# A change to a kernel

A Trainium2 kernel in raw Bass. Each change is traced through the code before it is run; then its result is given, and at the end why.

## The inputs

From the reference program:

~~~python
kernel_name = 'mk_gnn_preln_d4_gnn_r32_900d8f'
~~~

The reference program's inputs, by name, type and shape:

~~~text
x: float32 [256, 512]
src: int32 [4352]
dst: int32 [4352]
edge_weight: float32 [4352]
L0_gnn_W: float32 [512, 512]
L0_gnn_b: float32 [512]
L0_gnn_diffusion_weights: float32 [4]
L1_gnn_Ws: float32 [8, 512, 64]
L1_gnn_Wb: float32 [8, 64]
L1_gnn_a_w: float32 [8, 128]
L1_gnn_a_b: float32 [8]
L2_gnn_W_l: float32 [512, 512]
L2_gnn_b_l: float32 [512]
L2_gnn_W_r: float32 [512, 512]
L2_gnn_gamma: float32 [512]
L2_gnn_beta: float32 [512]
L3_gnn_weight: float32 [512, 512]
~~~

## The kernel

This version passes the check below. Parts that the changes do not touch are left out, as marked.

~~~python
from contextlib import ExitStack
import concourse.bass as bass
from concourse import mybir
ALU = mybir.AluOpType
ACT = mybir.ActivationFunctionType
F32 = mybir.dt.float32
BF16 = mybir.dt.bfloat16
F32R = mybir.dt.float32r
I32 = mybir.dt.int32
P = 128
EPS = 1e-5
SLOPE = 0.2
STEEP = 4.0
NO_EDGE = -1e30
FLOOR = -1e29
TINY = 1e-30
def gnn_program(nc: bass.Bass, x, edges, edge_w, w0, ws, wl_T, wr_T, w3_T, rows, cols, out):
    N, D = x.shape
    E = edge_w.shape[0] * edge_w.shape[1]
    H, DP = 8, 64
    NT = N // P
    KT = D // P
    ET = E // P
    PAIRS = ET // 2
    CHUNKS = [(0, 1), (1, 4), (4, 9), (9, 14), (14, PAIRS)]
    HP = H // 2
    HALF = H // 2
    ZB = 4
    PIECES = [(0, 0, D, 6), (1, 0, D // 2, 7), (1, D // 2, D, 0)]
    CGB = 0
    with ExitStack() as ctx:
        def sb(name, shape, dt=F32):
            return ctx.enter_context(nc.sbuf_tensor(name, shape, dt))
        sems = {}
        def sem(name):
            sems[name] = ctx.enter_context(nc.semaphore(name))
            return sems[name]
# ... lines 38 to 54 left out
        wr_s = ws_s
        w_part = [sb(f"w_{part}", [P, KT, D], F32R) for part in ("high", "low")]
        xT_part = [sb(f"xT_{part}", [P, KT, N], F32R) for part in ("high", "low")]
        THREE = ((0, 0), (0, 1), (1, 0))
        rows_s = sb("rows_s", [P, rows.shape[1]])
# ... lines 60 to 63 left out
        ab_b = rows_s[:, 2 * D + 4:2 * D + 4 + H]
        beta_b = rows_s[:, 2 * D + 4 + H:3 * D + 4 + H]
        a_b = rows_s[:, 3 * D + 4 + H:5 * D + 4 + H].rearrange("p (j n) -> p j n", j=2)
        ident = sb("ident", [P, P])
        eye = sb("eye", [P, NT, N])
        probs = sb("probs", [P, H, NT, N])
        eye_w = {i: probs[:, i - 1] for i in (1, 2)}
        eps_s = sb("eps_s", [P, 1])
        warm = sb("warm", [P, 1])
        prod = [sb("prod", [P, KT, D])[:, :, :], probs[:, 4:8].rearrange("p h t n -> p h (t n)")]
        prod_b = [hs[1][:, j, :] for j in range(2)]
        v_s = sb("v_s", [P, KT + 1, 2, H])
        v_part = [sb(f"v_{part}", [P, KT, 2 * H], F32R) for part in ("high", "low")]
        ident_r = sb("ident_r", [16, 16], F32R)
        wx = sb("wx", [P, NT, H, DP])
        cnt = sb("cnt", [P, NT, N])
        cnt_T = sb("cnt_T", [P, NT, N])
        sym = probs[:, 2]
        poly = [probs[:, 3], wx[:].rearrange("p t h d -> p (t h d)")[:, 0:NT * N].rearrange("p (t n) -> p t n", t=NT), probs[:, 3]]
        cnt_mean = eye
        mask = sb("mask", [P, NT, N])
        weighted_T = cnt_T
        rsum = sb("rsum", [P, NT])
        dinv = sb("dinv", [P, NT])
        dinv_w3 = sb("dinv_w3", [P, NT])
        rsum_w0 = sb("rsum_w0", [P, NT])
        deg = sb("deg", [P, NT])
        deg1 = sb("deg1", [P, NT])
        rdeg = sb("rdeg", [P, NT])
        sum0 = sb("sum0", [P, NT])
        nmean0 = sb("nmean0", [P, NT])
        sq0 = sb("sq0", [P, NT])
        bst = sb("bst", [P, 4, NT, 6])
        bmv = sb("bmv", [P, 4, NT, 2])
        sd = sb("sd", [P, 4, NT])
        rs = sb("rs", [P, 4, NT])
        nmr = sb("nmr", [P, 4, NT])
        hwb = agg2T[:].rearrange("p (t j) n -> p t (j n)", t=NT)
        tu = sb("tu", [P, NT, 2, H])
        tuT = [sb(f"tuT_{part}", [16, N], F32R) for part in ("high", "low")]
        zmax = sb("zmax", [P, NT, H])
        top = sb("top", [P, NT, H])
        smax = sb("smax", [P, NT, H])
        shift = sb("shift", [P, NT, H])
        t4 = sb("t4", [P, NT, H])
        z_s, term = ([buf[:, i].rearrange("p (t n) -> p t n", t=NT) for i in range(ZB)] for buf in (prod[0], w0_s))
        den = sb("den", [P, NT, H])
        rden = sb("rden", [P, NT, H])
        r_s = probs[:, 0:2].rearrange("p h t n -> p (h t) n")
        y_s = probs[:, 2:4].rearrange("p h t n -> p (h t) n")
        bn6 = sb("bn6", [P, KT, 6])
        bn2 = sb("bn2", [P, KT, 2])
        bn_sd = sb("bn_sd", [P, KT])
        bn_rs = sb("bn_rs", [P, KT])
        bn_sc = sb("bn_sc", [P, KT])
        bank = [ctx.enter_context(nc.psum_tensor(f"bank{i}", [P, 512], F32)) for i in range(8)]
        def halves(b):
            return bank[b][:, :].rearrange("p (a n) -> p a n", a=2)
        MIX = 4
        BY_DVE = (3, 5, 7)
        TB = (3, 6, 7)
        for name in ("ld_edges", "ld_ew", "ld_x0", "ld_x1", "ld_w0", "ld_ws", "ld_wl", "ld_wr",
                     "ld_w3", "ld_rows", "ld_cols", "node_ids", "ident_ok", "eye_ok", "eye_w_ok", "x2_beta", "identr_ok", "prod_ok", "zero_ok",
                     "edges_ok", "ew_ok", "hot_ok", "srcw0_ok", "counted", "srcw1_ok", "srcw2_ok",
                     "counts_pe", "cnt_dve", "cnt_act", "cntT_pe", "cntT_ok", "sym_ok", "dinv_ok", "rsum_ok", "y2s_ok",
                     "poly0_ok", "prod1_pe", "poly1_ok", "prod2_pe", "poly2_ok",
                     "mask_ok", "rdeg_ok", "rdegb_pe", "cntmean_ok",
                     "h0T_pe", "h0T_act", "h0T_act2", "hw_pe", "hwb_ok", "mix_pe", "mixrelu_ok", "sum0_ok", "nmean0_ok", "sq0_ok", "rs0_ok",
                     "v_ok", "vb_ok", "h1T_pe", "h1T_hi", "h1T_lo", "ws_hi", "ws_lo", "wr_hi", "wr_lo", "w3_hi", "w3_lo", "l2r_pe", "v_hi", "v_lo", "tu_pe", "tu_ok", "tuT_pe", "tuT_ok", "tuT_lo",
                     "ub_pe", "zmax_ok", "top_ok", "smax_ok", "shift_ok", "wx_pe", "wx_ok",
                     "relu4_ok", "t4_ok", "leaky_ok", "exp_ok", "term_ok", "termT_pe", "probs_act", "probs_dve", "att_pe", "scaled_ok", "x2_ok",
                     "h2T_pe", "h2T_hi", "h2T_lo", "agg2_pe", "agg2_act", "agg2_dve", "l2_pe", "relu_ok", "bn_ok", "bnsd_ok",
                     "bnaff_ok", "y_ok", "yT_pe", "weighed_pe", "wT_ok",
                     "agg3_pe", "agg3_hi", "agg3_lo", "l3_pe", "x_ok", "warm_ok", "stored", "dve_own", "act_own", "pool_own"):
            sem(name)
        for layer in range(4):
            for name in ("mv", "sd", "nmr", "h_act", "h_dve"):
                sem(f"ln{layer}_{name}")
        S = sems
        block = ctx.enter_context(nc.Block())
        @block.sync
        def _(sp):
# ... lines 146 to 149 left out
            sp.dma_start(w0_s[:], w0.rearrange("(k p) n -> p k n", p=P)).then_inc(S["ld_w0"], 16)
            sp.dma_start(rows_s[:], rows.broadcast_to([P, rows.shape[1]])).then_inc(S["ld_rows"], 16)
            sp.dma_start(cols_s[:], cols).then_inc(S["ld_cols"], 16)
            for dst, src, name in ((ws_s, ws, "ld_ws"), (wl_s, wl_T, "ld_wl"), (w3_s, w3_T, "ld_w3"), (wr_s, wr_T, "ld_wr")):
                if name == "ld_wr":
                    sp.wait_ge(S["ws_lo"], 1)
                sp.dma_start(dst[:], src.rearrange("(k p) n -> p k n", p=P)).then_inc(S[name], 16)
            for i, (t, a, b, _) in enumerate(PIECES):
# ... lines 158 to 161 left out
        def _(pool):
            nc.gpsimd.memset(eps_s[:], EPS).then_inc(S["zero_ok"], 1)
            nc.gpsimd.iota(node_id[:], pattern=[[1, N], [0, 2]], base=0, channel_multiplier=0,
                           allow_small_or_imprecise_dtypes=True).then_inc(S["node_ids"], 1)
            nc.gpsimd.memset(ident[:], 0.0).then_inc(S["pool_own"], 1)
            nc.gpsimd.memset(eye[:], 0.0).then_inc(S["pool_own"], 1)
            pool.wait_ge(S["pool_own"], 2)
            pool.wait_ge(S["ld_ew"], 16)
            nc.gpsimd.tensor_copy(ew_part[:, 0, :], ew[:]).then_inc(S["ew_ok"], 1)
            pool.wait_ge(S["ew_ok"], 1)
            nc.gpsimd.tensor_tensor(ew_rest[:, 0, :], ew[:], ew_part[:, 0, :], ALU.subtract).then_inc(S["pool_own"], 1)
            pool.wait_ge(S["pool_own"], 3)
            nc.gpsimd.tensor_copy(ew_part[:, 1, :], ew_rest[:, 0, :]).then_inc(S["ew_ok"], 1)
            pool.wait_ge(S["ew_ok"], 2)
            nc.gpsimd.tensor_tensor(ew_lo32[:], ew_rest[:, 0, :], ew_part[:, 1, :], ALU.subtract).then_inc(S["ew_ok"], 1)
            pool.wait_ge(S["ew_ok"], 3)
            nc.gpsimd.affine_select(out=ident[:], in_=ident[:], compare_op=ALU.not_equal, fill=1.0, base=0,
# ... lines 179 to 183 left out
            def middle_part(c):
                a, b = CHUNKS[c]
                pool.wait_ge(S["hot_ok"], 2 * c + 2)
                nc.gpsimd.tensor_tensor(
                    src_w[1][:, a:b], src_hot[:, a:b],
                    ew_part[:, 1, 2 * a:2 * b].rearrange("p (g i) -> p g i", i=2).unsqueeze(2).broadcast_to([P, b - a, N, 2]),
                    ALU.mult).then_inc(S["srcw1_ok"], 1)
                pool.wait_ge(S["srcw1_ok"], c + 1)
            def score_products(j):
                nc.gpsimd.tensor_tensor(prod[j], ws_s[:], a_b[:, j].unsqueeze(1).broadcast_to([P, KT, D]), ALU.mult
                                        ).then_inc(S["prod_ok"], 1)
                pool.wait_ge(S["prod_ok"], 2 * j + 1)
                nc.gpsimd.tensor_tensor(prod_b[j], wb_b, a_b[:, j], ALU.mult).then_inc(S["prod_ok"], 1)
                pool.wait_ge(S["prod_ok"], 2 * j + 2)
            for c in range(3):
# ... lines 199 to 203 left out
            def low_weights(raw, high_ok, low_ok):
                pool.wait_ge(S[high_ok], 1)
                nc.gpsimd.tensor_tensor(w_part[1][:], raw[:], w_part[0][:].bitcast(F32), ALU.subtract).then_inc(S[low_ok], 1)
                pool.wait_ge(S[low_ok], 1)
            low_weights(ws_s, "ws_hi", "ws_lo")
            middle_part(3)
            middle_part(4)
            for h in range(H):
                pool.wait_ge(S["relu4_ok"], h + 1)
                nc.gpsimd.tensor_tensor(term[h % ZB], term[h % ZB], z_s[h % ZB], ALU.add).then_inc(S["leaky_ok"], 1)
                pool.wait_ge(S["leaky_ok"], h + 1)
            low_weights(wr_s, "wr_hi", "wr_lo")
            for t, name in enumerate(("ln2_h_act", "ln2_h_dve")):
                pool.wait_ge(S[name], 1)
                if t:
                    pool.wait_ge(S["x2_beta"], t)
                nc.gpsimd.tensor_tensor(xs[2][:, t, :], xs[2][:, t, :], beta_b, ALU.add).then_inc(S["x2_beta"], 1)
            low_weights(w3_s, "w3_hi", "w3_lo")
        @block.scalar
        def _(act):
            def layernorm_act(layer):
                act.wait_ge(S[f"ln{layer}_mv"], NT)
                nc.scalar.activation(sd[:, layer, :], bmv[:, layer, :, 1], ACT.Sqrt, bias=eps_s[:, 0:1]).then_inc(S[f"ln{layer}_sd"], 1)
                act.wait_ge(S[f"ln{layer}_nmr"], 1)
                nc.scalar.activation(hs[layer][:, 0, :], xs[layer][:, 0, :], ACT.Relu, bias=nmr[:, layer, 0:1],
                                     scale=rs[:, layer, 0:1]).then_inc(S[f"ln{layer}_h_act"], 1)
            def weight_low(c):
                a, b = CHUNKS[c]
                act.wait_ge(S["hot_ok"], 2 * c + 2)
                for g in range(a, b):
                    for i in range(2):
                        last = nc.scalar.activation(src_w[2][:, g, :, i], src_hot[:, g, :, i], ACT.Copy,
                                                    scale=ew_lo32[:, 2 * g + i:2 * g + i + 1])
                last.then_inc(S["srcw2_ok"], 1)
# ... lines 238 to 257 left out
            for j in range(2):
                act.wait_ge(S["h0T_pe"], j + 1)
                nc.scalar.copy(h0T[:, 2 * j:2 * j + 2, :], halves(4 + j)).then_inc(S["h0T_act"], 1)
            act.wait_ge(S["counts_pe"], 2)
            nc.scalar.copy(cnt[:, 1, :], bank[1][:, 0:N]).then_inc(S["cnt_act"], 1)
            act.wait_ge(S["ld_rows"], 16)
            act.wait_ge(S["eye_ok"], 1)
# ... lines 265 to 268 left out
            act.wait_ge(S["ld_ws"], 16)
            nc.scalar.copy(w_part[0][:], ws_s[:]).then_inc(S["ws_hi"], 1)
            weight_low(4)
            act.wait_ge(S["dinv_ok"], 1)
            for t in range(NT):
                act.wait_ge(S["mix_pe"], t + 1)
                nc.scalar.activation(xs[1][:, t, :], bank[MIX + t][:], ACT.Relu, scale=dinv[:, t:t + 1]).then_inc(S["mixrelu_ok"], 1)
            layernorm_act(1)
            for j in range(2):
                act.wait_ge(S["h1T_pe"], j + 1)
                nc.scalar.copy(xT_part[0][:, 2 * j:2 * j + 2, :], halves(4 + j)).then_inc(S["h1T_hi"], 1)
            nc.scalar.activation(warm[:], eps_s[:], ACT.Exp).then_inc(S["warm_ok"], 1)
            act.wait_ge(S["tuT_pe"], 1)
            nc.scalar.copy(tuT[0][:], bank[3][0:16, 0:N]).then_inc(S["tuT_ok"], 1)
            def steep_side(h):
                act.wait_ge(S["zmax_ok"], NT * h + NT)
                if h >= ZB:
                    act.wait_ge(S["termT_pe"], h - ZB + 1)
                for dt in range(NT):
                    last = nc.scalar.activation(term[h % ZB][:, dt, :], z_s[h % ZB][:, dt, :], ACT.Relu, bias=t4[:, dt, h:h + 1],
                                                scale=STEEP)
                last.then_inc(S["relu4_ok"], 1)
            def exponentials(h):
                act.wait_ge(S["leaky_ok"], h + 1)
                act.wait_ge(S["shift_ok"], h // 2 + 1)
                for dt in range(NT):
                    last = nc.scalar.activation(term[h % ZB][:, dt, :], term[h % ZB][:, dt, :], ACT.Exp, bias=shift[:, dt, h:h + 1],
                                                scale=SLOPE)
                last.then_inc(S["exp_ok"], 1)
            def sources_first(h):
                act.wait_ge(S["termT_pe"], h + 1)
                nc.scalar.copy(probs[:, h], halves(TB[h % len(TB)])).then_inc(S["probs_act"], 1)
            act.wait_ge(S["t4_ok"], 1)
            steep_side(0)
# ... lines 303 to 311 left out
            act.wait_ge(S["wx_pe"], NT)
            nc.scalar.copy(w_part[0][:], wr_s[:]).then_inc(S["wr_hi"], 1)
            layernorm_act(2)
            for j in range(2):
                act.wait_ge(S["h2T_pe"], j + 1)
                nc.scalar.copy(xT_part[0][:, 2 * j:2 * j + 2, :], halves(4 + j)).then_inc(S["h2T_hi"], 1)
            act.wait_ge(S["agg2_pe"], 1)
            nc.scalar.copy(agg2T[:, 0:2, :], halves(0)).then_inc(S["agg2_act"], 1)
            act.wait_ge(S["ld_w3"], 16)
            act.wait_ge(S["l2r_pe"], 1)
            nc.scalar.copy(w_part[0][:], w3_s[:]).then_inc(S["w3_hi"], 1)
            for m in range(KT):
                act.wait_ge(S["l2_pe"], m + 1)
                nc.scalar.activation(r_s[:, m, :], bank[4 + m][:, 0:N], ACT.Relu,
                                     bias=cols_s[:, CGB + m:CGB + m + 1]).then_inc(S["relu_ok"], 1)
                act.wait_ge(S["bn_ok"], m + 1)
                nc.scalar.activation(bn_sd[:, m:m + 1], bn2[:, m, 1:2], ACT.Sqrt, bias=eps_s[:, 0:1]).then_inc(S["bnsd_ok"], 1)
            layernorm_act(3)
            act.wait_ge(S["weighed_pe"], 1)
            nc.scalar.copy(weighted_T[:], halves(2)).then_inc(S["wT_ok"], 1)
            for j in range(2):
                act.wait_ge(S["agg3_pe"], j + 1)
                nc.scalar.copy(xT_part[0][:, 2 * j:2 * j + 2, :], halves(4 + j)).then_inc(S["agg3_hi"], 1)
        @block.vector
        def _(dve):
            own = [0]
            def then(ins):
                own[0] += 1
                ins.then_inc(S["dve_own"], 1)
                dve.wait_ge(S["dve_own"], own[0])
            def layernorm_stats(layer, ready):
                for t in range(NT):
                    ready(t)
                    then(nc.vector.bn_stats(bst[:, layer, t, :], xs[layer][:, t, :]))
                    nc.vector.bn_aggr(bmv[:, layer, t, :], bst[:, layer, t, :]).then_inc(S[f"ln{layer}_mv"], 1)
            def layernorm_apply(layer):
                dve.wait_ge(S[f"ln{layer}_sd"], 1)
                then(nc.vector.reciprocal(rs[:, layer, :], sd[:, layer, :]))
                nc.vector.scalar_tensor_tensor(out=nmr[:, layer, :], in0=bmv[:, layer, :, 0], scalar=-1.0, in1=rs[:, layer, :],
                                               op0=ALU.mult, op1=ALU.mult).then_inc(S[f"ln{layer}_nmr"], 1)
                dve.wait_ge(S[f"ln{layer}_nmr"], 1)
                then(nc.vector.tensor_scalar(hs[layer][:, 1, :], xs[layer][:, 1, :], rs[:, layer, 1:2], nmr[:, layer, 1:2],
                                             ALU.mult, ALU.add))
                nc.vector.tensor_scalar(hs[layer][:, 1, :], hs[layer][:, 1, :], 0.0, None, ALU.max).then_inc(S[f"ln{layer}_h_dve"], 1)
            def one_hot(hot, which, c):
                a, b = CHUNKS[c]
                idx = edges_bf[:, which, 2 * a:2 * b].rearrange("p (g i) -> p g i", i=2)
                nc.vector.tensor_tensor(hot[:, a:b], idx.unsqueeze(2).broadcast_to([P, b - a, N, 2]),
                                        node_id[:].unsqueeze(1).broadcast_to([P, b - a, N, 2]), ALU.is_equal).then_inc(S["hot_ok"], 1)
            def weight_high(c):
                a, b = CHUNKS[c]
                if c + 1 < len(CHUNKS):
                    dve.wait_ge(S["counted"], c + 1)
                else:
                    dve.wait_ge(S["counts_pe"], NT)
                dve.wait_ge(S["srcw1_ok"], c + 1)
                dve.wait_ge(S["srcw2_ok"], c + 1)
                part = ew_part[:, 0, 2 * a:2 * b].rearrange("p (g i) -> p g i", i=2)
                nc.vector.tensor_tensor(src_w[0][:, a:b], src_hot[:, a:b], part.unsqueeze(2).broadcast_to([P, b - a, N, 2]),
                                        ALU.mult).then_inc(S["srcw0_ok"], 1)
            dve.wait_ge(S["ld_edges"], 16)
            then(nc.vector.tensor_copy(edges_bf[:], edges_i[:]))
            dve.wait_ge(S["node_ids"], 1)
            for c in range(len(CHUNKS)):
                one_hot(dst_hot, 1, c)
                one_hot(src_hot, 0, c)
                if c == 2:
                    dve.wait_ge(S["ln0_sd"], 1)
                    then(nc.vector.reciprocal(rs[:, 0, :], sd[:, 0, :]))
                    nc.vector.tensor_tensor(nmr[:, 0, :], nmean0[:], rs[:, 0, :], ALU.mult).then_inc(S["ln0_nmr"], 1)
            dve.wait_ge(S["ew_ok"], 1)
            weight_high(0)
            weight_high(1)
            def score_vectors(j):
                dve.wait_ge(S["prod_ok"], 2 * j + 2)
                nc.vector.tensor_reduce(v_s[:, 0:KT, j, :], prod[j].rearrange("p k (h d) -> p k h d", d=DP),
                                        mybir.AxisListType.X, ALU.add).then_inc(S["v_ok"], 1)
                nc.vector.tensor_reduce(v_s[:, KT, j, :], prod_b[j].rearrange("p (h d) -> p h d", d=DP),
                                        mybir.AxisListType.X, ALU.add).then_inc(S["v_ok"], 1)
            dve.wait_ge(S["counts_pe"], 1)
            nc.vector.tensor_copy(cnt[:, 0, :], bank[0][:, 0:N]).then_inc(S["cnt_dve"], 1)
            dve.wait_ge(S["cntT_pe"], 1)
            dve.wait_ge(S["cnt_dve"], 1)
            dve.wait_ge(S["cnt_act"], 1)
            dve.wait_ge(S["eye_ok"], 1)
            for t in range(NT):
                nc.vector.tensor_tensor(sym[:, t, :], cnt[:, t, :], halves(3)[:, t, :], ALU.add).then_inc(S["cntT_ok"], 1)
            for t in range(NT):
                dve.wait_ge(S["cntT_ok"], t + 1)
                nc.vector.scalar_tensor_tensor(out=sym[:, t, :], in0=sym[:, t, :], scalar=1.0, in1=eye[:, t, :], op0=ALU.min,
                                               op1=ALU.add, accum_out=rsum[:, t:t + 1]).then_inc(S["sym_ok"], 1)
            dve.wait_ge(S["sym_ok"], NT)
            dve.wait_ge(S["ld_rows"], 16)
# ... lines 405 to 410 left out
            for t in range(NT):
                nc.vector.scalar_tensor_tensor(out=poly[0][:, t, :], in0=sym[:, t, :], scalar=dinv_w3[:, t:t + 1], in1=eye_w[2][:, t, :],
                                               op0=ALU.mult, op1=ALU.add).then_inc(S["poly0_ok"], 1)
            nc.vector.tensor_scalar(rsum_w0[:], rsum[:], dw_b[:, 0:1], None, ALU.mult).then_inc(S["y2s_ok"], 1)
            for t in range(NT):
                nc.vector.tensor_scalar(cnt_T[:, t, :], halves(3)[:, t, :], 1.0, 0.0, ALU.mult, ALU.add,
                                        accum_out=deg[:, t:t + 1]).then_inc(S["cntT_ok"], 1)
            dve.wait_ge(S["cntT_ok"], 2 * NT)
            then(nc.vector.tensor_scalar(deg1[:], deg[:], 1.0, None, ALU.max))
            nc.vector.reciprocal(rdeg[:], deg1[:]).then_inc(S["rdeg_ok"], 1)
            dve.wait_ge(S["prod1_pe"], 1)
            dve.wait_ge(S["eye_w_ok"], 2)
            for t in range(NT):
                nc.vector.scalar_tensor_tensor(out=poly[1][:, t, :], in0=halves(4)[:, t, :], scalar=dinv[:, t:t + 1], in1=eye_w[1][:, t, :],
                                               op0=ALU.mult, op1=ALU.add).then_inc(S["poly1_ok"], 1)
            score_vectors(0)
            dve.wait_ge(S["prod2_pe"], 1)
            dve.wait_ge(S["y2s_ok"], 1)
            for t in range(NT):
                nc.vector.scalar_tensor_tensor(out=poly[2][:, t, :], in0=eye[:, t, :], scalar=rsum_w0[:, t:t + 1], in1=halves(5)[:, t, :],
                                               op0=ALU.mult, op1=ALU.add).then_inc(S["poly2_ok"], 1)
            dve.wait_ge(S["hw_pe"], 1)
            nc.vector.tensor_tensor(hwb[:, 0, :], bank[6][:], b0_b, ALU.add).then_inc(S["hwb_ok"], 1)
            dve.wait_ge(S["hw_pe"], 2)
            nc.vector.tensor_tensor(hwb[:, 1, :], bank[7][:], b0_b, ALU.add).then_inc(S["hwb_ok"], 1)
            score_vectors(1)
            dve.wait_ge(S["v_ok"], 4)
            nc.vector.tensor_tensor(v_s[:, KT, 0, :], v_s[:, KT, 0, :], ab_b, ALU.add).then_inc(S["vb_ok"], 1)
            v_f = v_s[:, 0:KT].rearrange("p k j h -> p k (j h)")
            nc.vector.tensor_copy(v_part[0][:], v_f).then_inc(S["v_hi"], 1)
            def residual_0(t):
                dve.wait_ge(S["mixrelu_ok"], t + 1)
                then(nc.vector.tensor_tensor(xs[1][:, t, :], xs[1][:, t, :], xs[0][:, t, :], ALU.add))
            layernorm_stats(1, residual_0)
            dve.wait_ge(S["v_hi"], 1)
            nc.vector.tensor_tensor(v_part[1][:], v_f, v_part[0][:].bitcast(F32), ALU.subtract).then_inc(S["v_lo"], 1)
            layernorm_apply(1)
            weight_high(2)
            for j in range(2):
                dve.wait_ge(S["h1T_hi"], j + 1)
                nc.vector.tensor_tensor(xT_part[1][:, 2 * j:2 * j + 2, :], halves(4 + j), xT_part[0][:, 2 * j:2 * j + 2, :].bitcast(F32),
                                        ALU.subtract).then_inc(S["h1T_lo"], 1)
            weight_high(3)
            dve.wait_ge(S["tu_pe"], 1)
            dve.wait_ge(S["vb_ok"], 1)
            nc.vector.tensor_tensor(tu[:].rearrange("p t j h -> p t (j h)"), bank[3][:, 0:32].rearrange("p (t c) -> p t c", t=NT),
                                    v_s[:, KT].rearrange("p j h -> p (j h)").unsqueeze(1).broadcast_to([P, NT, 2 * H]),
                                    ALU.add).then_inc(S["tu_ok"], 1)
            dve.wait_ge(S["cntT_ok"], 2 * NT)
            nc.vector.tensor_scalar(mask[:], cnt_T[:], 0.0, NO_EDGE, ALU.is_equal, ALU.mult).then_inc(S["mask_ok"], 1)
            dve.wait_ge(S["rdegb_pe"], 1)
            dve.wait_ge(S["eye_w_ok"], 2)
            dve.wait_ge(S["poly2_ok"], NT)
            nc.vector.tensor_tensor(cnt_mean[:], cnt[:], bank[1][:, 0:N].unsqueeze(1).broadcast_to([P, NT, N]), ALU.mult
                                    ).then_inc(S["cntmean_ok"], 1)
            dve.wait_ge(S["ident_ok"], 1)
            nc.vector.tensor_copy(ident_r[:], ident[0:16, 0:16]).then_inc(S["identr_ok"], 1)
            dve.wait_ge(S["tu_ok"], 1)
            nc.vector.tensor_scalar(t4[:], tu[:, :, 0, :], STEEP, None, ALU.mult).then_inc(S["t4_ok"], 1)
            dve.wait_ge(S["tuT_ok"], 1)
            nc.vector.tensor_tensor(tuT[1][:], bank[3][0:16, 0:N], tuT[0][:].bitcast(F32), ALU.subtract).then_inc(S["tuT_lo"], 1)
            def masked_source(h, dt):
                if dt == 0 and h % 2 == 0:
                    dve.wait_ge(S["ub_pe"], h // 2 + 1)
                if dt == 0 and h >= ZB:
                    dve.wait_ge(S["leaky_ok"], h - ZB + 1)
                nc.vector.tensor_tensor_reduce(
                    out=z_s[h % ZB][:, dt, :], in0=halves(4 + h // 2 % 2)[:, h % 2, :], in1=mask[:, dt, :], scale=1.0, scalar=FLOOR,
                    op0=ALU.add, op1=ALU.max, accum_out=zmax[:, dt, h:h + 1]).then_inc(S["zmax_ok"], 1)
            def shifts(g, between=lambda i: None):
                hh = slice(2 * g, 2 * g + 2)
                t_v = tu[:, :, 0, hh]
                dve.wait_ge(S["zmax_ok"], 4 * g + 4)
                nc.vector.tensor_tensor(top[:, :, hh], t_v, zmax[:, :, hh], ALU.add).then_inc(S["top_ok"], 1)
                between(0)
                dve.wait_ge(S["top_ok"], g + 1)
                nc.vector.scalar_tensor_tensor(out=smax[:, :, hh], in0=top[:, :, hh], scalar=SLOPE, in1=top[:, :, hh],
                                               op0=ALU.mult, op1=ALU.max).then_inc(S["smax_ok"], 1)
                between(1)
                dve.wait_ge(S["smax_ok"], g + 1)
                nc.vector.scalar_tensor_tensor(out=shift[:, :, hh], in0=t_v, scalar=SLOPE, in1=smax[:, :, hh],
                                               op0=ALU.mult, op1=ALU.subtract).then_inc(S["shift_ok"], 1)
            def times_counts(h, dt):
                if dt == 0:
                    dve.wait_ge(S["exp_ok"], h + 1)
                nc.vector.tensor_tensor_reduce(
                    out=term[h % ZB][:, dt, :], in0=term[h % ZB][:, dt, :], in1=cnt_T[:, dt, :], scale=1.0, scalar=0.0,
                    op0=ALU.mult, op1=ALU.add, accum_out=den[:, dt, h:h + 1]).then_inc(S["term_ok"], 1)
            def project_1_out(t):
                dve.wait_ge(S["wx_pe"], t + 1)
                nc.vector.tensor_tensor(wx[:, t].rearrange("p h d -> p (h d)"), bank[6 + t][:], wb_b, ALU.add).then_inc(S["wx_ok"], 1)
            def attention_out(half):
                hh = slice(HALF * half, HALF * half + HALF)
# ... lines 504 to 507 left out
                for dt in range(NT):
                    dve.wait_ge(S["att_pe"], NT * half + dt + 1)
                    nc.vector.tensor_tensor(
                        xs[2][:, dt, cols_h].rearrange("p (h d) -> p h d", d=DP), bank[dt][:, cols_h].rearrange("p (h d) -> p h d", d=DP),
                        rden[:, dt, hh].unsqueeze(2).broadcast_to([P, HALF, DP]), ALU.mult).then_inc(S["scaled_ok"], 1)
                for dt in range(NT):
                    dve.wait_ge(S["scaled_ok"], NT * half + dt + 1)
# ... lines 515 to 526 left out
            def sources_first(h):
                dve.wait_ge(S["termT_pe"], h + 1)
                nc.vector.tensor_copy(probs[:, h], halves(TB[h % len(TB)])).then_inc(S["probs_dve"], 1)
# ... lines 530 to 541 left out
                if h == 5:
                    attention_out(0)
            sources_first(H - 1)
            attention_out(1)
            layernorm_stats(2, lambda t: dve.wait_ge(S["x2_ok"], NT + t + 1))
            layernorm_apply(2)
            for j in range(2):
                dve.wait_ge(S["h2T_hi"], j + 1)
                nc.vector.tensor_tensor(xT_part[1][:, 2 * j:2 * j + 2, :], halves(4 + j), xT_part[0][:, 2 * j:2 * j + 2, :].bitcast(F32),
                                        ALU.subtract).then_inc(S["h2T_lo"], 1)
            dve.wait_ge(S["agg2_pe"], 2)
            nc.vector.tensor_copy(agg2T[:, 2:4, :], halves(1)).then_inc(S["agg2_dve"], 1)
            for m in range(KT):
                dve.wait_ge(S["relu_ok"], m + 1)
                then(nc.vector.bn_stats(bn6[:, m, :], r_s[:, m, :]))
                nc.vector.bn_aggr(bn2[:, m, :], bn6[:, m, :]).then_inc(S["bn_ok"], 1)
                dve.wait_ge(S["bnsd_ok"], m + 1)
                one = slice(m, m + 1)
                then(nc.vector.reciprocal(bn_rs[:, one], bn_sd[:, one]))
                then(nc.vector.tensor_tensor(bn_sc[:, one], bn_rs[:, one], cols_s[:, CGB + KT + m:CGB + KT + m + 1], ALU.mult))
                nc.vector.tensor_scalar(y_s[:, m, :], r_s[:, m, :], bn2[:, m, 0:1], bn_sc[:, one], ALU.subtract, ALU.mult
                                        ).then_inc(S["y_ok"], 1)
            def residual_2(t):
                dve.wait_ge(S["yT_pe"], t + 1)
                dve.wait_ge(S["x2_beta"], NT)
                then(nc.vector.tensor_tensor(xs[3][:, t, :], bank[t][:], xs[2][:, t, :], ALU.add))
            layernorm_stats(3, residual_2)
            layernorm_apply(3)
            for j in range(2):
                dve.wait_ge(S["agg3_hi"], j + 1)
                nc.vector.tensor_tensor(xT_part[1][:, 2 * j:2 * j + 2, :], halves(4 + j), xT_part[0][:, 2 * j:2 * j + 2, :].bitcast(F32),
                                        ALU.subtract).then_inc(S["agg3_lo"], 1)
            for i, (t, a, b, out_bank) in enumerate(PIECES):
                dve.wait_ge(S["l3_pe"], i + 1)
                nc.vector.tensor_tensor(xs[4][:, t, a:b], bank[out_bank][:, a:b], xs[3][:, t, a:b], ALU.add).then_inc(S["x_ok"], 1)
        @block.tensor
        def _(pe):
            def project_1(t, a, b):
                for k in range(a, b):
                    for i, (x_part, part) in enumerate(THREE):
                        last = nc.tensor.matmul(bank[6 + t][:], xT_part[x_part][:, k, t * P:(t + 1) * P], w_part[part][:, k, :],
                                                start=(k + i == 0), stop=(k == KT - 1 and i == 2))
                if b == KT:
                    last.then_inc(S["wx_pe"], 1)
            def count_edges(c):
                pe.wait_ge(S["hot_ok"], 2 * c + 2)
                for g in range(*CHUNKS[c]):
                    for i in range(2):
                        for half in range(NT):
                            last = nc.tensor.matmul(bank[half][:, 0:N], src_hot[:, g, half * P:(half + 1) * P, i],
                                                    dst_hot[:, g, :, i], start=(g + i == 0), stop=(g == PAIRS - 1 and i == 1))
                            if g == PAIRS - 1 and i == 1:
                                last.then_inc(S["counts_pe"], 1)
                            elif g == CHUNKS[c][1] - 1 and i == 1 and half == NT - 1:
                                last.then_inc(S["counted"], 1)
            def weigh_edges(a, b):
                for e in range(a, b):
                    for c, (first, _) in enumerate(CHUNKS):
                        if e == a and 2 * CHUNKS[c][1] > a and 2 * first <= a or e == 2 * first:
                            for part in range(3):
                                pe.wait_ge(S[f"srcw{part}_ok"], c + 1)
                    for half in range(NT):
                        for part in range(3):
# ... lines 605 to 609 left out
            def transpose_h(layer, name):
                for t in range(NT):
                    pe.wait_ge(S[f"ln{layer}_" + ("h_act", "h_dve")[t]], 1)
                    for k in range(KT):
                        last = nc.tensor.transpose(halves(4 + k // 2)[:, k % 2, t * P:(t + 1) * P],
                                                   hs[layer][:, t, k * P:(k + 1) * P], ident[:])
                        if t == NT - 1 and k % 2:
                            last.then_inc(S[name], 1)
            def project_0(t, a, b):
                for k in range(a, b):
                    last = nc.tensor.matmul(bank[6 + t][:], h0T[:, k, t * P:(t + 1) * P], w0_s[:, k, :], start=(k == 0), stop=(k == KT - 1))
                if b == KT:
                    last.then_inc(S["hw_pe"], 1)
            def row_of(bank_ap, col_of):
                for t in range(NT):
                    last = nc.tensor.matmul(bank_ap[:, t * P:(t + 1) * P], col_of(t).broadcast_to([P, P]), ident[:], start=True, stop=True)
                return last
            def sym_times(mat, out_halves):
                for m in range(NT):
                    for k in range(NT):
                        last = nc.tensor.matmul(out_halves[:, m, :], sym[:, k, m * P:(m + 1) * P], mat[:, k, :], start=(k == 0), stop=(k == NT - 1))
                return last
            def aggregate_T(layer, mat, banks, name):
                for k in range(KT):
                    for t in range(NT):
                        last = nc.tensor.matmul(halves(banks[k // 2])[:, k % 2, :], hs[layer][:, t, k * P:(k + 1) * P], mat[:, t, :],
                                                start=(t == 0), stop=(t == NT - 1))
                    if k % 2:
                        last.then_inc(S[name], 1)
# ... lines 639 to 656 left out
            pe.wait_ge(S["rdeg_ok"], 1)
            row_of(bank[1], lambda t: rdeg[:, t:t + 1]).then_inc(S["rdegb_pe"], 1)
            project_0(1, 0, 2)
            pe.wait_ge(S["poly1_ok"], NT)
# ... lines 661 to 663 left out
            for t in range(NT):
                for k in range(NT):
                    if t == 0:
                        pe.wait_ge(S["hwb_ok"], k + 1)
                    last = nc.tensor.matmul(bank[MIX + t][:], poly[2][:, k, t * P:(t + 1) * P], hwb[:, k, :], start=(k == 0), stop=(k == NT - 1))
                last.then_inc(S["mix_pe"], 1)
            weigh_edges(0, 8)
            transpose_h(1, "h1T_pe")
            weigh_edges(8, 10)
            pe.wait_ge(S["h1T_hi"], 2)
            pe.wait_ge(S["h1T_lo"], 2)
            pe.wait_ge(S["v_lo"], 1)
            for t in range(NT):
                for k in range(KT):
                    for i, (x_part, part) in enumerate(THREE):
                        last = nc.tensor.matmul(bank[3][:, 16 * t:16 * t + 16], xT_part[x_part][:, k, t * P:(t + 1) * P], v_part[part][:, k],
                                                start=(k + i == 0), stop=(k == KT - 1 and i == 2))
            last.then_inc(S["tu_pe"], 1)
            pe.wait_ge(S["ws_hi"], 1)
            pe.wait_ge(S["ws_lo"], 1)
            project_1(0, 0, 1)
            pe.wait_ge(S["tu_ok"], 1)
            for t in range(NT):
                last = nc.tensor.transpose(bank[3][0:16, t * P:(t + 1) * P], tu[:, t].rearrange("p j h -> p (j h)"), ident[:])
            last.then_inc(S["tuT_pe"], 1)
            project_1(0, 1, 2)
            pe.wait_ge(S["tuT_lo"], 1)
            pe.wait_ge(S["identr_ok"], 1)
            def source_rows(g):
                for r in range(2):
                    row = H + 2 * g + r
                    for part in range(2):
                        last = nc.tensor.matmul(halves(4 + g % 2)[:, r, :], ident_r[:, row:row + 1].broadcast_to([16, P]), tuT[part][:],
                                                start=(part == 0), stop=(part == 1))
                last.then_inc(S["ub_pe"], 1)
            source_rows(0)
            source_rows(1)
            def wait_probs(h):
                if h in BY_DVE:
                    pe.wait_ge(S["probs_dve"], sum(i <= h for i in BY_DVE))
                else:
                    pe.wait_ge(S["probs_act"], sum(i <= h for i in range(H) if i not in BY_DVE))
            def transpose_terms(h):
                pe.wait_ge(S["term_ok"], NT * h + NT)
                if h >= len(TB):
                    wait_probs(h - len(TB))
                elif h:
                    pe.wait_ge(S["wx_ok"], h)
                for dt in range(NT):
                    for st in range(NT):
                        last = nc.tensor.transpose(halves(TB[h % len(TB)])[:, st, dt * P:(dt + 1) * P], term[h % ZB][:, dt, st * P:(st + 1) * P],
                                                   ident[:])
                last.then_inc(S["termT_pe"], 1)
            def attend(h):
                wait_probs(h)
                for dt in range(NT):
                    for st in range(NT):
                        last = nc.tensor.matmul(bank[dt][:, h * DP:(h + 1) * DP], probs[:, h, st, dt * P:(dt + 1) * P],
                                                wx[:, st, h, :], start=(st == 0), stop=(st == NT - 1))
                    if h % HALF == HALF - 1:
                        last.then_inc(S["att_pe"], 1)
            project_1(0, 2, KT)
            pe.wait_ge(S["zmax_ok"], 4)
            source_rows(2)
            project_1(1, 0, 2)
            pe.wait_ge(S["zmax_ok"], 8)
            source_rows(3)
            project_1(1, 2, 3)
            transpose_terms(0)
            project_1(1, 3, KT)
            transpose_terms(1)
            weigh_edges(10, 12)
            pe.wait_ge(S["wx_ok"], NT)
            pe.wait_ge(S["cntmean_ok"], 1)
# ... lines 738 to 747 left out
            pe.wait_ge(S["h2T_lo"], 2)
            pe.wait_ge(S["wr_hi"], 1)
            pe.wait_ge(S["wr_lo"], 1)
            for m in range(KT):
                for k in range(KT):
                    for i, (x_part, part) in enumerate(THREE):
                        last = nc.tensor.matmul(bank[4 + m][:, 0:N], w_part[part][:, k, m * P:(m + 1) * P], xT_part[x_part][:, k, :],
                                                start=(k + i == 0), stop=False)
            last.then_inc(S["l2r_pe"], 1)
            pe.wait_ge(S["agg2_act"], 1)
            pe.wait_ge(S["agg2_dve"], 1)
# ... lines 759 to 774 left out
            aggregate_T(3, weighted_T, (4, 5), "agg3_pe")
            pe.wait_ge(S["w3_hi"], 1)
            pe.wait_ge(S["w3_lo"], 1)
            for t, a, b, out_bank in PIECES:
                for k in range(KT):
# ... lines 780 to 786 left out
def kernel(x, src, dst, edge_weight, L0_gnn_W, L0_gnn_b, L0_gnn_diffusion_weights, L1_gnn_Ws, L1_gnn_Wb, L1_gnn_a_w,
# ... lines 788 to 791 left out
    def a(v):
        return np.asarray(v)
# ... lines 794 to 811 left out
    ins = [nc.dram_tensor(k, v.shape, mybir.dt.from_np(v.dtype), kind="ExternalInput").ap() for k, v in arrays.items()]
    out = nc.dram_tensor("out", x.shape, F32, kind="ExternalOutput").ap()
# ... lines 814 to 817 left out
~~~

## The check

Each version is built for the chip and then run in the instruction-level simulator with its race detector on. The run must end, and the outputs must be finite and agree with the reference within bounds. A version can fail by a data race, a semaphore race, a deadlock, NaN or inf, wrong values, a read of memory that it has not written, or a refusal by the build. The simulator fills memory that was never written with NaN and refuses most reads of bytes that still belong to an earlier tile.

## Change 1, to the kernel above

~~~diff
--- before.py
+++ after.py
@@ -73,7 +73,8 @@
         prod = [sb("prod", [P, KT, D])[:, :, :], probs[:, 4:8].rearrange("p h t n -> p h (t n)")]
         prod_b = [hs[1][:, j, :] for j in range(2)]
         v_s = sb("v_s", [P, KT + 1, 2, H])
-        v_part = [sb(f"v_{part}", [P, KT, 2 * H], F32R) for part in ("high", "low")]
+        v_part = [sb(f"v_{part}", [P, KT + 1, 2 * H], F32R) for part in ("high", "low")]
+        ones_r = sb("ones_r", [1, N], F32R)
         ident_r = sb("ident_r", [16, 16], F32R)
         wx = sb("wx", [P, NT, H, DP])
         cnt = sb("cnt", [P, NT, N])
@@ -119,6 +120,7 @@
         bank = [ctx.enter_context(nc.psum_tensor(f"bank{i}", [P, 512], F32)) for i in range(8)]
         def halves(b):
             return bank[b][:, :].rearrange("p (a n) -> p a n", a=2)
+        TU = 0
         MIX = 4
         BY_DVE = (3, 5, 7)
         TB = (3, 6, 7)
@@ -129,7 +131,7 @@
                      "poly0_ok", "prod1_pe", "poly1_ok", "prod2_pe", "poly2_ok",
                      "mask_ok", "rdeg_ok", "rdegb_pe", "cntmean_ok",
                      "h0T_pe", "h0T_act", "h0T_act2", "hw_pe", "hwb_ok", "mix_pe", "mixrelu_ok", "sum0_ok", "nmean0_ok", "sq0_ok", "rs0_ok",
-                     "v_ok", "vb_ok", "h1T_pe", "h1T_hi", "h1T_lo", "ws_hi", "ws_lo", "wr_hi", "wr_lo", "w3_hi", "w3_lo", "l2r_pe", "v_hi", "v_lo", "tu_pe", "tu_ok", "tuT_pe", "tuT_ok", "tuT_lo",
+                     "v_ok", "vb_ok", "h1T_pe", "h1T_hi", "h1T_lo", "ws_hi", "ws_lo", "wr_hi", "wr_lo", "w3_hi", "w3_lo", "l2r_pe", "v_hi", "v_lo", "tu_pe", "tu_ok", "tuT_pe", "tuT_ok", "tuT_lo", "ones_ok",
                      "ub_pe", "zmax_ok", "top_ok", "smax_ok", "shift_ok", "wx_pe", "wx_ok",
                      "relu4_ok", "t4_ok", "leaky_ok", "exp_ok", "term_ok", "termT_pe", "probs_act", "probs_dve", "att_pe", "scaled_ok", "x2_ok",
                      "h2T_pe", "h2T_hi", "h2T_lo", "agg2_pe", "agg2_act", "agg2_dve", "l2_pe", "relu_ok", "bn_ok", "bnsd_ok",
@@ -279,7 +281,7 @@
                 nc.scalar.copy(xT_part[0][:, 2 * j:2 * j + 2, :], halves(4 + j)).then_inc(S["h1T_hi"], 1)
             nc.scalar.activation(warm[:], eps_s[:], ACT.Exp).then_inc(S["warm_ok"], 1)
             act.wait_ge(S["tuT_pe"], 1)
-            nc.scalar.copy(tuT[0][:], bank[3][0:16, 0:N]).then_inc(S["tuT_ok"], 1)
+            nc.scalar.copy(tuT[0][:], bank[3][0:2 * H, 0:N]).then_inc(S["tuT_ok"], 1)
             def steep_side(h):
                 act.wait_ge(S["zmax_ok"], NT * h + NT)
                 if h >= ZB:
@@ -436,7 +438,8 @@
             score_vectors(1)
             dve.wait_ge(S["v_ok"], 4)
             nc.vector.tensor_tensor(v_s[:, KT, 0, :], v_s[:, KT, 0, :], ab_b, ALU.add).then_inc(S["vb_ok"], 1)
-            v_f = v_s[:, 0:KT].rearrange("p k j h -> p k (j h)")
+            dve.wait_ge(S["vb_ok"], 1)
+            v_f = v_s[:].rearrange("p k j h -> p k (j h)")
             nc.vector.tensor_copy(v_part[0][:], v_f).then_inc(S["v_hi"], 1)
             def residual_0(t):
                 dve.wait_ge(S["mixrelu_ok"], t + 1)
@@ -451,11 +454,6 @@
                 nc.vector.tensor_tensor(xT_part[1][:, 2 * j:2 * j + 2, :], halves(4 + j), xT_part[0][:, 2 * j:2 * j + 2, :].bitcast(F32),
                                         ALU.subtract).then_inc(S["h1T_lo"], 1)
             weight_high(3)
-            dve.wait_ge(S["tu_pe"], 1)
-            dve.wait_ge(S["vb_ok"], 1)
-            nc.vector.tensor_tensor(tu[:].rearrange("p t j h -> p t (j h)"), bank[3][:, 0:32].rearrange("p (t c) -> p t c", t=NT),
-                                    v_s[:, KT].rearrange("p j h -> p (j h)").unsqueeze(1).broadcast_to([P, NT, 2 * H]),
-                                    ALU.add).then_inc(S["tu_ok"], 1)
             dve.wait_ge(S["cntT_ok"], 2 * NT)
             nc.vector.tensor_scalar(mask[:], cnt_T[:], 0.0, NO_EDGE, ALU.is_equal, ALU.mult).then_inc(S["mask_ok"], 1)
             dve.wait_ge(S["rdegb_pe"], 1)
@@ -465,10 +463,14 @@
                                     ).then_inc(S["cntmean_ok"], 1)
             dve.wait_ge(S["ident_ok"], 1)
             nc.vector.tensor_copy(ident_r[:], ident[0:16, 0:16]).then_inc(S["identr_ok"], 1)
+            nc.vector.tensor_scalar(ones_r[:], cnt[0:1, 0, :], 0.0, 1.0, ALU.mult, ALU.add).then_inc(S["ones_ok"], 1)
+            dve.wait_ge(S["tuT_ok"], 1)
+            nc.vector.tensor_tensor(tuT[1][:], bank[3][0:2 * H, 0:N], tuT[0][:].bitcast(F32), ALU.subtract).then_inc(S["tuT_lo"], 1)
+            dve.wait_ge(S["tu_pe"], 1)
+            nc.vector.tensor_copy(tu[:].rearrange("p t j h -> p t (j h)"), bank[TU][:, 0:NT * 2 * H].rearrange("p (t c) -> p t c", t=NT)
+                                  ).then_inc(S["tu_ok"], 1)
             dve.wait_ge(S["tu_ok"], 1)
             nc.vector.tensor_scalar(t4[:], tu[:, :, 0, :], STEEP, None, ALU.mult).then_inc(S["t4_ok"], 1)
-            dve.wait_ge(S["tuT_ok"], 1)
-            nc.vector.tensor_tensor(tuT[1][:], bank[3][0:16, 0:N], tuT[0][:].bitcast(F32), ALU.subtract).then_inc(S["tuT_lo"], 1)
             def masked_source(h, dt):
                 if dt == 0 and h % 2 == 0:
                     dve.wait_ge(S["ub_pe"], h // 2 + 1)
@@ -551,16 +553,20 @@
                                         ALU.subtract).then_inc(S["h2T_lo"], 1)
             dve.wait_ge(S["agg2_pe"], 2)
             nc.vector.tensor_copy(agg2T[:, 2:4, :], halves(1)).then_inc(S["agg2_dve"], 1)
-            for m in range(KT):
-                dve.wait_ge(S["relu_ok"], m + 1)
-                then(nc.vector.bn_stats(bn6[:, m, :], r_s[:, m, :]))
-                nc.vector.bn_aggr(bn2[:, m, :], bn6[:, m, :]).then_inc(S["bn_ok"], 1)
+            def norm_features(m):
                 dve.wait_ge(S["bnsd_ok"], m + 1)
                 one = slice(m, m + 1)
                 then(nc.vector.reciprocal(bn_rs[:, one], bn_sd[:, one]))
                 then(nc.vector.tensor_tensor(bn_sc[:, one], bn_rs[:, one], cols_s[:, CGB + KT + m:CGB + KT + m + 1], ALU.mult))
                 nc.vector.tensor_scalar(y_s[:, m, :], r_s[:, m, :], bn2[:, m, 0:1], bn_sc[:, one], ALU.subtract, ALU.mult
                                         ).then_inc(S["y_ok"], 1)
+            for m in range(KT):
+                dve.wait_ge(S["relu_ok"], m + 1)
+                then(nc.vector.bn_stats(bn6[:, m, :], r_s[:, m, :]))
+                nc.vector.bn_aggr(bn2[:, m, :], bn6[:, m, :]).then_inc(S["bn_ok"], 1)
+                if m:
+                    norm_features(m - 1)
+            norm_features(KT - 1)
             def residual_2(t):
                 dve.wait_ge(S["yT_pe"], t + 1)
                 dve.wait_ge(S["x2_beta"], NT)
@@ -673,20 +679,16 @@
             pe.wait_ge(S["h1T_hi"], 2)
             pe.wait_ge(S["h1T_lo"], 2)
             pe.wait_ge(S["v_lo"], 1)
-            for t in range(NT):
-                for k in range(KT):
-                    for i, (x_part, part) in enumerate(THREE):
-                        last = nc.tensor.matmul(bank[3][:, 16 * t:16 * t + 16], xT_part[x_part][:, k, t * P:(t + 1) * P], v_part[part][:, k],
-                                                start=(k + i == 0), stop=(k == KT - 1 and i == 2))
-            last.then_inc(S["tu_pe"], 1)
+            for k in range(KT):
+                for i, (x_part, part) in enumerate(THREE):
+                    nc.tensor.matmul(bank[3][0:2 * H, 0:N], v_part[part][:, k], xT_part[x_part][:, k, :], start=(k + i == 0), stop=False)
+            pe.wait_ge(S["ones_ok"], 1)
+            for part in range(2):
+                last = nc.tensor.matmul(bank[3][0:2 * H, 0:N], v_part[part][0:1, KT], ones_r[:], start=False, stop=(part == 1))
+            last.then_inc(S["tuT_pe"], 1)
             pe.wait_ge(S["ws_hi"], 1)
             pe.wait_ge(S["ws_lo"], 1)
             project_1(0, 0, 1)
-            pe.wait_ge(S["tu_ok"], 1)
-            for t in range(NT):
-                last = nc.tensor.transpose(bank[3][0:16, t * P:(t + 1) * P], tu[:, t].rearrange("p j h -> p (j h)"), ident[:])
-            last.then_inc(S["tuT_pe"], 1)
-            project_1(0, 1, 2)
             pe.wait_ge(S["tuT_lo"], 1)
             pe.wait_ge(S["identr_ok"], 1)
             def source_rows(g):
@@ -697,6 +699,11 @@
                                                 start=(part == 0), stop=(part == 1))
                 last.then_inc(S["ub_pe"], 1)
             source_rows(0)
+            for t in range(NT):
+                for part in range(2):
+                    last = nc.tensor.matmul(bank[TU][:, 2 * H * t:2 * H * (t + 1)], tuT[part][:, t * P:(t + 1) * P], ident_r[:],
+                                            start=(part == 0), stop=(part == 1))
+            last.then_inc(S["tu_pe"], 1)
             source_rows(1)
             def wait_probs(h):
                 if h in BY_DVE:
@@ -722,7 +729,7 @@
                                                 wx[:, st, h, :], start=(st == 0), stop=(st == NT - 1))
                     if h % HALF == HALF - 1:
                         last.then_inc(S["att_pe"], 1)
-            project_1(0, 2, KT)
+            project_1(0, 1, KT)
             pe.wait_ge(S["zmax_ok"], 4)
             source_rows(2)
             project_1(1, 0, 2)
~~~

### Trace

1. Hunks in order.
 - `v_part` grows from KT to KT+1 slots; a new `ones_r` [1, N] in F32R.
 - `TU = 0` names PSUM bank 0. Semaphore `ones_ok` is added.
 - ACT's `tuT[0]` copy spells 16 as `2 * H`.
 - DVE gains a wait on `vb_ok`, and `v_f` covers all KT+1 slots of `v_s`.
 - DVE's `tu` add from bank 3 is removed.
 - After `ident_r`, DVE now does `ones_r`, then `tuT[1]` (moved earlier), then a `tu` copy from bank 0, then `t4`.
 - The batch-norm loop is split: `norm_features(m - 1)` runs after stats of m.
 - PE computes bank 3 rows 0:16 directly as the transposed scores, plus a one-row bias matmul; `tuT_pe` moves there. The PE transposes and `project_1(0, 1, 2)` go.
 - PE adds the `tu` matmuls into bank 0 between `source_rows(0)` and `source_rows(1)`.
 - `project_1(0, 2, KT)` becomes `project_1(0, 1, KT)`.

2. Sizes: `halves` and bank use give N = 256, NT = 2, D = 512, KT = 4, H = 8. `v_part[part]` is [128, 5, 16]; `v_s[:]` rearranged is [128, 5, 16]. Who writes slot 4? `score_vectors` writes `v_s[:, KT, j, :]` for j = 0, 1, covered by `dve.wait_ge(S["v_ok"], 4)`. The bias add to j = 0 increments `vb_ok`, and the new `dve.wait_ge(S["vb_ok"], 1)` stands before the copy that now reads slot 4. The Trainium skill's VectorE page says that queue order alone does not make a same-engine read after write safe, so that wait is needed, and it is present. `v_part[1]` waits for `v_hi` and follows the same DVE queue. All five slots of both parts are written before `v_lo`.

3. Bias value: is slot 4 the complete bias on partition 0, so that one row is enough? The removed add used `v_s[:, KT]` as a per-partition copy of the bias, broadcast only over t; the rows come from `rows.broadcast_to([P, ...])`. So partition 0 holds the whole bias. `v_part[0][0:1, KT]` is [1, 16] and `ones_r[:]` is [1, 256], both on partition 0; the product is [16, 256], with high plus low summed. Value matches the old addition.

4. `ones_r`: input is `cnt[0:1, 0, :]`, written by DVE with `cnt_dve` waited on long before. Counts are finite, so 0·cnt + 1 = 1. The output is written as F32R by the engine, as `ident_r` is. PE waits `ones_ok` ≥ 1 before reading.

5. Bank 3 accumulation. PE: k = 0, i = 0 has `start=True`; k = 0, i = 1 through k = 3, i = 2 accumulate; the two `ones_r` matmuls accumulate, the last with stop. No other matmul enters bank 3 between them. Outputs are 16 partitions by 256 columns, 1 KiB of one bank. Operands: `v_part[part][:, k]` [128, 16] stationary, `xT_part[x_part][:, k, :]` [128, 256] moving, contraction over 128 features. Row j·8 + h of the result is score (j, h), columns are nodes, which is what the old transpose placed there. `THREE` pairs high-high, high-low, low-high as before.
 Earlier readers of bank 3 are DVE's `sym` adds and `cnt_T` ops, waited by DVE at `cntT_ok` 2·NT before the later `v_lo` that PE waits for. Those reads are ordered.

6. Bank 3 readers: ACT copies after `tuT_pe`; DVE subtracts after `tuT_ok`; PE next writes bank 3 in `transpose_terms(0)`, behind `tuT_lo`. No two engines share the bank at once.

7. Bank 0. PE writes columns 0:32 for t = 0 (0:16) and t = 1 (16:32). The second `start=True` clears bits over the bank, not data; the first group is already complete, so nothing is lost. Operands: `tuT[part][:, t*P:(t+1)*P]` [16, 128], `ident_r` [16, 16], out [128, 16], in `tu`'s (t, j, h) order. Both parts are waited on: `tuT_lo` implies `tuT_ok`, and `identr_ok` is waited.
 Does an earlier or later user of bank 0 collide? The count copy `cnt[:, 0, :]` signals `cnt_dve`, which DVE itself waits for before later work that PE waits for. Later, `attend(0)` writes bank 0, behind probs, `termT_pe`, `term_ok`, `exp_ok`, `leaky_ok`, `relu4_ok`, `t4_ok`, `tu_ok`: the DVE read has ended. DVE's `cnt_mean` reads bank 1, a different bank. Lines 639 to 656 and 661 to 663 are left out; any bank 0 use there cannot be seen.

8. Cycle of waits? PE: wait `ones_ok` → DVE must have passed `h1T_lo`, `weight_high(3)`, mask, `rdegb_pe` (PE signalled it earlier), `poly2_ok`, `identr_ok`. `weight_high(3)` needs `srcw1_ok` 4 from Pool, behind `ws_lo`, behind ACT's `ws_hi`; ACT issues that well before `tuT_pe`. `counted` 4 comes from PE's edge counting, before `counts_pe`, which DVE already passed. So `ones_ok` arrives with nothing needed from PE's later queue.
 Then `tuT_pe` → ACT `tuT_ok` → DVE `tuT_lo` → PE `source_rows(0)`, `tu_pe` → DVE `tu_ok`, `t4_ok`. DVE's `masked_source(0, 0)` waits `ub_pe` 1, already issued ahead of `tu_pe`. The old DVE order had `tu` before `tuT`; the new one is swapped consistently with PE. This chain ends.

9. Waits removed with the old block: `tu_pe` and `vb_ok` on DVE, `tu_ok` on PE. The first reappears before the copy, the second before `v_f`, and PE no longer reads `tu`. The remaining readers, `t4` and then `shifts` on DVE, still stand behind the wait on `tu_ok`. The copy from `bank[TU]` is [128, 2, 16] into [128, 2, 16].

10. `project_1(0, 0, 1)` then `project_1(0, 1, KT)`: k = 0, then 1, 2, 3. `start` only at k + i = 0; `wx_pe` is incremented once at b = KT. Interleaved matmuls go to banks 4, 0, 5, not 6. `source_rows` banks 4 and 5 were read for `h1T_hi` and `h1T_lo`, both waited at 2.

11. Batch norm. m = 0: stats, `bn_ok` 1. m = 1: wait `relu_ok` 2; ACT reaches relu 1 after `bn_ok` 1 and the square root of 0; DVE does stats 1, `bn_ok` 2, then norm 0 with `bnsd_ok` 1. m = 3: stats 3, norm 2, then norm 3 with `bnsd_ok` 4. No cycle. Does norm read `bn2[:, m]` safely? `bnsd_ok` m+1 follows ACT's wait on `bn_ok` m+1, so the aggregate has finished. `r_s` is probs 0:2 and `y_s` is probs 2:4, disjoint; `y_ok` still counts in order of m.

12. Legality and space. The F32R matmuls have 16 or 256 moving columns, 16-column and 128-column stationary operands, and contractions of 128, 16 and 1; outputs are fp32 within one bank at partition 0. The Trainium skill states no limit against a 16-column F32R stationary operand, nor one that admits it; 16 moving columns and a 16-row F32R contraction are used in the passing code. SBUF growth is 128 bytes for `v_part` plus 1 KiB for `ones_r` per partition. The total cannot be formed, as lines 38 to 54 hold many buffers; this remains a small risk of a refusal.

13. Weighing: no printed line gives a race, a cycle or a wrong value. The riskiest new access is PE's write of bank 0 beside DVE's earlier count read and the later attention writes; `pe.wait_ge(S["tuT_lo"], 1)` closes the first side and the `t4_ok` to `probs_act` chain the second. Residual doubt lies in SBUF space and the unseen use of bank 0. The forecast is a pass.

Verdict before the run: it passes the check (chance of passing: 86 in 100).

### Result

The version passed the check.

## Why change 1 passed

A near version failed with a data race:

~~~text
PsumBankConflict: PSUM bank conflict (core 0): DVE READ(bank3) and the earlier Activation READ(bank3) both use PSUM bank 3, partitions 0-31, and nothing orders them: the earlier instruction is Activation instruction #58 and engine DVE is only synchronized with Activation instructions through #57.
Prior Instruction I-244 : ACT TensorCopy out=[dt.float32@tuT_s_set:[[256, 16], [1, 256]]] in=[dt.float32@bank3_set:[[512, 16], [1, 256]]]  update:S[tuT_copy]++1
[cut]
~~~

From that version to this one:

~~~diff
--- before.py
+++ after.py
@@ -102,5 +102,4 @@
         hwb = agg2T[:].rearrange("p (t j) n -> p t (j n)", t=NT)
         tu = sb("tu", [P, NT, 2, H])
-        tuT_s = sb("tuT_s", [2 * H, N])
         tuT = [sb(f"tuT_{part}", [16, N], F32R) for part in ("high", "low")]
         zmax = sb("zmax", [P, NT, H])
@@ -133,5 +132,5 @@
                      "mask_ok", "rdeg_ok", "rdegb_pe", "cntmean_ok",
                      "h0T_pe", "h0T_act", "h0T_act2", "hw_pe", "hwb_ok", "mix_pe", "mixrelu_ok", "sum0_ok", "nmean0_ok", "sq0_ok", "rs0_ok",
-                     "v_ok", "vb_ok", "h1T_pe", "h1T_hi", "h1T_lo", "ws_hi", "ws_lo", "wr_hi", "wr_lo", "w3_hi", "w3_lo", "l2r_pe", "v_hi", "v_lo", "tu_pe", "tu_ok", "tuT_pe", "tuT_ok", "tuT_lo", "tuT_copy", "ones_ok",
+                     "v_ok", "vb_ok", "h1T_pe", "h1T_hi", "h1T_lo", "ws_hi", "ws_lo", "wr_hi", "wr_lo", "w3_hi", "w3_lo", "l2r_pe", "v_hi", "v_lo", "tu_pe", "tu_ok", "tuT_pe", "tuT_ok", "tuT_lo", "ones_ok",
                      "ub_pe", "zmax_ok", "top_ok", "smax_ok", "shift_ok", "wx_pe", "wx_ok",
                      "relu4_ok", "t4_ok", "leaky_ok", "exp_ok", "term_ok", "termT_pe", "probs_act", "probs_dve", "att_pe", "scaled_ok", "x2_ok",
@@ -284,5 +283,4 @@
             act.wait_ge(S["tuT_pe"], 1)
             nc.scalar.copy(tuT[0][:], bank[3][0:2 * H, 0:N]).then_inc(S["tuT_ok"], 1)
-            nc.scalar.copy(tuT_s[:], bank[3][0:2 * H, 0:N]).then_inc(S["tuT_copy"], 1)
             def steep_side(h):
                 act.wait_ge(S["zmax_ok"], NT * h + NT)
@@ -702,7 +700,8 @@
                 last.then_inc(S["ub_pe"], 1)
             source_rows(0)
-            pe.wait_ge(S["tuT_copy"], 1)
-            for t in range(NT):
-                last = nc.tensor.transpose(bank[TU][:, 2 * H * t:2 * H * (t + 1)], tuT_s[:, t * P:(t + 1) * P], ident[0:2 * H, 0:2 * H])
+            for t in range(NT):
+                for part in range(2):
+                    last = nc.tensor.matmul(bank[TU][:, 2 * H * t:2 * H * (t + 1)], tuT[part][:, t * P:(t + 1) * P], ident_r[:],
+                                            start=(part == 0), stop=(part == 1))
             last.then_inc(S["tu_pe"], 1)
             source_rows(1)
~~~

The easiest place to break is bank 3 after `tuT_pe`, where ACT and DVE both read the transposed scores. Here ACT reads it once, in `nc.scalar.copy(tuT[0][:], bank[3][0:2 * H, 0:N]).then_inc(S["tuT_ok"], 1)`. DVE's subtraction stands behind `dve.wait_ge(S["tuT_ok"], 1)`, so the two reads cannot overlap.

The near version had a second ACT read, `nc.scalar.copy(tuT_s[:], bank[3][0:2 * H, 0:N])`, signalling only `tuT_copy`. DVE waited on `tuT_ok`, that is, on the first copy. The message says this: DVE is synchronized with Activation through #57, and #58, whose printed instruction I-244 updates `tuT_copy`, is unordered. The DVE side is not printed; it is likely the subtraction into `tuT[1]`. Only PE waited on `tuT_copy`.

The passing version drops that read. PE rebuilds `tu` from `tuT[part]` in SBUF through `ident_r`, after `pe.wait_ge(S["tuT_lo"], 1)`, which follows `tuT_ok`.

The rule comes from the message, and the Trainium skill's PSUM page agrees: two engines on one bank and 32-partition quadrant collide, even read against read. The chip is not run.

The trace in hindsight. The forecast was right. Step 6 decided it: "ACT copies after `tuT_pe`; DVE subtracts after `tuT_ok`" is the order that the near version broke.

Step 13 ranked bank 0 as the riskiest access, whereas the near failure sits in bank 3, which step 6 had already closed. Step 7 left unseen bank 0 use in left-out lines open, and step 12 left open the SBUF total and the F32R operands; the pass settles all three for the build and the simulator. The growth recounts to 2 × 16 × 4 = 128 bytes plus 256 × 4 = 1024 bytes per partition.

To carry over. When a change adds or removes a PSUM read on one engine, check that the semaphore another engine waits on covers the last access to that bank and quadrant, reads included, and not just an earlier one.
